# A change to a kernel

A Trainium2 kernel in Tile. Each change is traced through the code before it is run; then its result is given, and at the end why.

## The inputs

From the reference program:

~~~python
kernel_name = 'mk_sandwich_d1_jaxref_r2_320b6b'
_drawn_inputs = setup_inputs
def setup_inputs(seed: int=0):
    np.random.seed(seed)
    _w = jnp.asarray
    def _L0_attn_setup():
        import jax, jax.numpy as jnp
        import numpy as np
        D_MODEL = 512
        NUM_HEADS = 16
        HEAD_DIM = D_MODEL // NUM_HEADS
        ALPHA = 1.0
        key = jax.random.key(seed)
        ks = jax.random.split(key, 9)
        B, T, D = (2, 1024, D_MODEL)
        s = 1.0 / np.sqrt(D)
        inp = {'x': jax.random.normal(ks[0], (B, T, D), dtype=jnp.float32), 'Wq': jax.random.uniform(ks[1], (D, D), jnp.float32, -s, s), 'bq': jax.random.uniform(ks[2], (D,), jnp.float32, -s, s), 'Wk': jax.random.uniform(ks[3], (D, D), jnp.float32, -s, s), 'bk': jax.random.uniform(ks[4], (D,), jnp.float32, -s, s), 'Wv': jax.random.uniform(ks[5], (D, D), jnp.float32, -s, s), 'bv': jax.random.uniform(ks[6], (D,), jnp.float32, -s, s), 'Wo': jax.random.uniform(ks[7], (D, D), jnp.float32, -s, s), 'bo': jax.random.uniform(ks[8], (D,), jnp.float32, -s, s)}
        return inp
    _L0_attn_in = _L0_attn_setup()
    def _L0_ffn_setup():
        import jax, jax.numpy as jnp
        import numpy as np
        IN_FEATURES = 512
        ACT_BITS = 4
        def _hadamard(size: int) -> np.ndarray:
            h = np.array([[1.0]], dtype=np.float64)
            while h.shape[0] < size:
                h = np.block([[h, h], [h, -h]])
            return (h / np.sqrt(size)).astype(np.float32)
        def _quantize_activations(x, bits=ACT_BITS):
            pos = 2 ** (bits - 1) - 1
            neg = 2 ** (bits - 1)
            scale = jnp.clip(jnp.max(jnp.abs(jax.lax.stop_gradient(x)), axis=-1, keepdims=True), 1e-05) / pos
            q = jnp.clip(jnp.round(x / scale), -neg, pos) * scale
            return x + jax.lax.stop_gradient(q - x)
        def _ternary_quantize_ste(w):
            scale = jnp.clip(jnp.mean(jnp.abs(jax.lax.stop_gradient(w)), axis=1, keepdims=True), 1e-05)
            n = w / scale
            tern = jnp.where(n > 0.5, 1.0, jnp.where(n < -0.5, -1.0, 0.0))
            q = tern * scale
            return w + jax.lax.stop_gradient(q - w)
        key = jax.random.key(seed)
        k1, k2 = jax.random.split(key)
        x = jax.random.normal(k1, (8, 4096, IN_FEATURES), dtype=jnp.float32)
        bound = 1.0 / np.sqrt(IN_FEATURES)
        weight = jax.random.uniform(k2, (512, IN_FEATURES), dtype=jnp.float32, minval=-bound, maxval=bound)
        return {'x': x, 'weight': weight}
    _L0_ffn_in = _L0_ffn_setup()
    _d = {'L0_attn_x': _L0_attn_in['x'], 'L0_attn_Wq': _L0_attn_in['Wq'], 'L0_attn_bq': _L0_attn_in['bq'], 'L0_attn_Wk': _L0_attn_in['Wk'], 'L0_attn_bk': _L0_attn_in['bk'], 'L0_attn_Wv': _L0_attn_in['Wv'], 'L0_attn_bv': _L0_attn_in['bv'], 'L0_attn_Wo': _L0_attn_in['Wo'], 'L0_attn_bo': _L0_attn_in['bo'], 'L0_ffn_weight': _L0_ffn_in['weight']}
    _x0 = _d['L0_attn_x']
    _d['L0_attn_x'] = jax.random.normal(jax.random.fold_in(jax.random.key(seed), 1), (8, 1024, 512), dtype=_x0.dtype)
    del _x0
    return _d
def setup_inputs(seed=0):
    import zlib
    import numpy as np
    out = dict(_drawn_inputs(seed))
    spreads = {}
    factors = {}
    for name, (base, spread) in spreads.items():
        noise = np.random.default_rng([zlib.crc32(name.encode()), seed]).standard_normal(out[name].shape)
        drawn = base * np.exp(spread * noise) if base else spread * noise
        out[name] = jnp.asarray(drawn.astype(out[name].dtype))
    for name, factor in factors.items():
        out[name] = (out[name] * factor).astype(out[name].dtype)
    return out
~~~

## The kernel

This version passes the check below. Parts that the changes do not touch are left out, as marked.

~~~python
import math
from contextlib import ExitStack
import concourse.bass as bass
import concourse.tile as tile
from concourse import mybir
from concourse.masks import make_identity
from concourse._compat import with_exitstack
F32 = mybir.dt.float32
BF16 = mybir.dt.bfloat16
I32 = mybir.dt.int32
AF = mybir.ActivationFunctionType
ALU = mybir.AluOpType
AX = mybir.AxisListType
P = 128
B, T, D = 8, 1024, 512
H, HD = 16, 32
KD = D // P
CT = 512
NCHUNK = T // CT
TPC = CT // P
HPG = P // HD
NG = H // HPG
EPS = 1e-5
SCALE_MIN = 1e-5
QPOS = 7.0
MASKED = -3.0e38
ROUND = 12582912.0
ROOT_HD = math.sqrt(HD)
SLACK = 1.01
BAND_LIMIT = 12.5
NORM, REST = 4, 14
# ... lines 32 to 47 left out
):
    nc = tc.nc
    PSUM = bass.MemoryType.PSUM
    xf = x.rearrange("b t d -> (b t) d")
    of = out.rearrange("b t d -> (b t) d")
    const = ctx.enter_context(tc.tile_pool(name="const", bufs=1))
    ident = const.tile([P, P], F32, name="ident")
    make_identity(nc, ident)
    ident_bf = const.tile([P, P], BF16, name="ident_bf")
    nc.vector.tensor_copy(ident_bf, ident)
    neghalf = const.tile([P, TPC], F32, name="neghalf")
    nc.gpsimd.memset(neghalf, -0.5)
    round_col = const.tile([P, 1], F32, name="round_col")
    nc.gpsimd.memset(round_col, ROUND)
    half1 = const.tile([P, 1], F32, name="half1")
    nc.gpsimd.memset(half1, 0.5)
    ones = const.tile([P, P], F32, name="ones")
    nc.gpsimd.memset(ones, 1.0)
    decay_cols = const.tile([P, 2, 2], F32, name="decay_cols")
# ... lines 67 to 76 left out
    head_rows = const.tile([P, HD], BF16, name="head_rows")
# ... lines 78 to 80 left out
    bq_sb = const.tile([P, KD], F32, name="bq_sb")
    bk_sb = const.tile([P, KD], F32, name="bk_sb")
    bvT_sb = const.tile([P, KD], F32, name="bvT_sb")
    had_sb = const.tile([P, P], F32, name="had_sb")
    had0_sb = const.tile([P, P], F32, name="had0_sb")
    bqk_step = const.tile([P, 2, 2], F32, name="bqk_step")
    bo2 = const.tile([P, D], F32, name="bo2")
    allmax = const.tile([P, 1], F32, name="allmax")
    nc.gpsimd.memset(allmax, 0.0)
    ternT = const.tile([P, KD, D], BF16, name="ternT")
    wscale_row = const.tile([P, D], F32, name="wscale_row")
    def rstd_of(small, var, n, name):
        r = small.tile([P, n], F32, tag=f"rstd{n}", name=name)
        nc.gpsimd.tensor_scalar(r, var, EPS, None, ALU.add)
        nc.gpsimd.tensor_tensor(r, r, neghalf[:, :n], ALU.pow)
        return r
    def stats(small, src, name):
        st = small.tile([P, 6], F32, tag="st", name=f"st_{name}")
        mv = small.tile([P, 2], F32, tag="mv", name=f"mv_{name}")
        nc.vector.bn_stats(st, src)
        nc.vector.bn_aggr(mv, st)
        return mv
    def norm_in(pools, row0, xnT, t, name):
        xc = pools.row.tile([P, D], F32, tag="xc", name=f"xc_{name}", bufs=2)
# ... lines 105 to 108 left out
        xn = pools.row.tile([P, D], F32, tag="w", name=f"xn_{name}", bufs=1)
        nmr = pools.small.tile([P, 1], F32, tag="nmr", name=f"nmr_{name}")
# ... lines 111 to 114 left out
        pt = pools.ps_m.tile([P, KD, P], F32, tag="pm", name=f"xnT_ps_{name}")
# ... lines 116 to 119 left out
    def project(pools, name, lhs, rhs):
        ps = pools.ps_m.tile([P, D], F32, tag="pm", name=f"{name}_ps")
        for k in range(KD):
            nc.tensor.matmul(ps, lhs(k), rhs(k), start=(k == 0), stop=(k == KD - 1))
        return ps
    def project_qk(pools, which, w, bias_sb, dst, xnT, o, n):
        osl = slice(o * P, (o + 1) * P)
        ps = project(pools, f"{which}_{n}_{o}", lambda k: w[:, k, osl], lambda k: xnT[:, k, :])
        nc.scalar.activation(dst[:, o, :], ps, AF.Identity, bias=bias_sb[:, o : o + 1])
    def project_v(pools, w, v, xnT, t, n):
        tsl = slice(t * P, (t + 1) * P)
        ps = project(pools, f"v_{n}_{t}", lambda k: xnT[:, k, tsl], lambda k: w[:, k, :])
        nc.scalar.copy(v[:, t, :], ps)
    def rest(pools, n, row0, oT, warm=(0, 0, 0), last=False, made=None, homes=("wT", "qi")):
        row, small = pools.row, pools.small
        yield
        xr = row.tile([P, D], F32, tag="u3" if last else "xr", name=f"xr_{n}", bufs=1)
        nc.sync.dma_start(xr, xf[row0, :])
        if not made:
            ps = project(pools, f"o_{n}", oT, lambda k: wo_sb[:, k, :])
        yield
        if made:
            y = made()
        else:
            y = row.tile([P, D], F32, tag="y", name=f"y_{n}", bufs=2)
# ... lines 145 to 147 left out
        ca = small.tile([P, 1], F32, tag="ca", name=f"ca_{n}")
        nc.gpsimd.tensor_scalar(ca, mva[:, 0:1], ra, -1.0, ALU.mult, ALU.mult)
        yield
        x1 = row.tile([P, D], F32, tag="x1", name=f"x1_{n}", bufs=3)
        nc.vector.scalar_tensor_tensor(x1, y, ra, xr, ALU.mult, ALU.add)
        half = D // 2
        u = row.tile([P, D], F32, tag=homes[0], name=f"u_{n}", bufs=1)
# ... lines 155 to 157 left out
        w = row.tile([P, 2, 2, P], F32, tag="w", name=f"w_{n}", bufs=1)
# ... lines 159 to 161 left out
        pt = pools.ps_m.tile([P, KD, P], F32, tag="pm", name=f"wT_ps_{n}")
# ... lines 163 to 166 left out
        wT = row.tile([P, KD, P], F32, tag=homes[0], name=f"wT_{n}", bufs=1)
        nc.scalar.copy(wT, pt)
        yield
        xh = pools.ps_m.tile([P, D], F32, tag="pm", name=f"h_{n}_ps")
# ... lines 171 to 180 left out
        var = small.tile([P, 1], F32, tag="var", name=f"var_{n}")
# ... lines 182 to 184 left out
        rb = small.tile([P, 1], F32, tag="rstd1", name=f"rstd_b_{n}")
# ... lines 186 to 188 left out
        sc = small.tile([P, 1], F32, tag="sc", name=f"sc_{n}")
# ... lines 190 to 192 left out
        isc = small.tile([P, 1], F32, tag="isc", name=f"isc_{n}")
# ... lines 194 to 196 left out
        qf = row.tile([P, D], F32, tag=homes[0], name=f"qf_{n}", bufs=1)
        nc.scalar.activation(qf, xh, AF.Identity, bias=round_col, scale=isc)
        qi = row.tile([P, D], BF16, tag=homes[1], name=f"qi_{n}", bufs=1)
        nc.vector.tensor_scalar(qi, qf, ROUND, QPOS, ALU.subtract, ALU.min)
        yield
        pq = pools.ps_m.tile([P, KD, P], BF16, tag="pm", name=f"qiT_ps_{n}")
# ... lines 203 to 206 left out
        qiT = row.tile([P, KD, P], BF16, tag=homes[1], name=f"qiT_{n}", bufs=1)
# ... lines 208 to 211 left out
        y2 = row.tile(
# ... lines 213 to 218 left out
        cc = small.tile([P, 1], F32, tag="cc", name=f"cc_{n}")
        if last:
            nc.vector.tensor_scalar(mvc[:, 0:1], mvc[:, 0:1], -1.0, None, ALU.mult)
            nc.vector.scalar_tensor_tensor(cc, mvc[:, 0:1], rc, ca, ALU.mult, ALU.add)
            yield
            left, right = slice(0, half), slice(half, D)
            nc.scalar.activation(y2[:, right], y2[:, right], AF.Identity, bias=cc, scale=rc)
            nc.vector.tensor_scalar(y2[:, left], y2[:, left], rc, cc, ALU.mult, ALU.add)
            for cols in (left, right):
                nc.vector.tensor_tensor(y2[:, cols], y2[:, cols], x1[:, cols], ALU.add)
                nc.sync.dma_start(of[row0, cols], y2[:, cols])
            yield
            return
        nc.gpsimd.tensor_scalar(cc, mvc[:, 0:1], rc, -1.0, ALU.mult, ALU.mult)
        nc.gpsimd.tensor_tensor(cc, cc, ca, ALU.add)
        yield
        nc.scalar.activation(y2, y2, AF.Identity, bias=cc, scale=rc)
        nc.gpsimd.tensor_tensor(y2, y2, x1, ALU.add)
        nc.sync.dma_start(of[row0, :], y2)
        yield
    class Pools:
        pass
    class Banks:
        def __init__(self, pool):
            self.pool, self.turn, self.named = pool, 0, None
        def tile(self, shape, dtype, tag, name):
            at, self.named = self.turn if self.named is None else self.named, None
            self.turn = (at + 1) % 3
            return self.pool.tile(shape, dtype, tag=f"{tag}{at}", name=name)
    def band():
        es = ExitStack()
        pools = Pools()
        pools.row = es.enter_context(tc.tile_pool(name="row", bufs=2))
        pools.small = es.enter_context(tc.tile_pool(name="small", bufs=4))
        big = es.enter_context(tc.tile_pool(name="big", bufs=2))
        wts = es.enter_context(tc.tile_pool(name="wts", bufs=1))
        pools.ps_m = Banks(es.enter_context(tc.tile_pool(name="ps_m", bufs=1, space=PSUM)))
        ps_s = es.enter_context(tc.tile_pool(name="ps_s", bufs=1, space=PSUM))
        ps_a = es.enter_context(tc.tile_pool(name="ps_a", bufs=1, space=PSUM))
        small, row = pools.small, pools.row
        class Chunk:
            def __init__(self, at):
                self.at = at
                self.b, self.c = divmod(at, NCHUNK)
                self.n = f"{self.b}_{self.c}"
                self.made = [None, None]
        def norm_tile(ch, t):
            if t == 0:
                ch.xnT = big.tile([P, KD, CT], F32, tag="xnT", name=f"xnT_{ch.n}")
            r0 = ch.b * T + ch.c * CT + t * P
            return norm_in(pools, slice(r0, r0 + P), ch.xnT, t, f"{ch.n}_{t}")
        def norms_of(ch, which, srcs):
            ps = pools.ps_m.tile([P, CT], F32, tag="pm", name=f"n{which}_{ch.n}")
            for g, sq in enumerate(srcs):
                nc.tensor.matmul(
                    ps[g * HD : (g + 1) * HD, :], head_rows, sq, start=True, stop=True
                )
            return ps
        def largest_of(ch, which, ps):
            m = small.tile([P, 1], F32, tag=f"m{which}", name=f"m{which}_{ch.n}")
            nc.vector.tensor_reduce(m, ps, AX.X, ALU.max)
            return m
        def squares(ch, which, src):
            sq = row.tile([P, KD, CT], BF16, tag="sq", name=f"sq{which}_{ch.n}", bufs=1)
            for o in range(0, KD, 2):
                nc.scalar.activation(sq[:, o : o + 2, :], src[:, o : o + 2, :], AF.Square)
            return [sq[:, o, :] for o in range(KD)]
        HB = 2
        HW = HB * P
        class Weight:
            def __init__(self, w, name):
                self.w, self.name = w, name
                self.a11, self.a12 = w[:, :HB, :HW], w[:, HB:, :HW]
                self.a21, self.a22 = w[:, :HB, HW:], w[:, HB:, HW:]
            def combine(self):
                made = []
                for i in (1, 2, 4):
                    made.append(wts.tile([P, HB, HW], F32, name=f"{self.name}_s{i}"))
                s1, s2, s4 = made
                nc.gpsimd.tensor_tensor(s1, self.a21, self.a22, ALU.add)
                nc.gpsimd.tensor_tensor(s2, s1, self.a11, ALU.subtract)
                nc.gpsimd.tensor_tensor(s4, self.a12, s2, ALU.subtract)
                self.parts = {1: self.a11, 2: self.a12, 3: s4, 5: s1, 6: s2}
            def replace(self, engine=nc.gpsimd):
                engine.tensor_tensor(self.a21, self.a11, self.a21, ALU.subtract)
                engine.tensor_scalar(self.a22, self.a22, -1.0, None, ALU.mult)
                self.parts.update({4: self.a22, 7: self.a21})
        class Projections:
            ORDER = (1, 2, 6, 7, 5, 4, 3)
            def __init__(self, ch, before):
                self.ch, self.before, self.done, self.undrained = ch, before, 0, []
                x = ch.xnT
                self.parts = {1: x[:, :HB, :HW], 2: x[:, HB:, :HW], 3: x[:, HB:, HW:]}
                ch.qT = big.tile([P, KD, CT], F32, tag="qT", name=f"qT_{ch.n}")
                ch.kT = big.tile([P, KD, CT], F32, tag="kT", name=f"kT_{ch.n}")
                ch.v = big.tile([P, TPC, D], F32, tag="v", name=f"v_{ch.n}")
            def combine(self, which, engine=nc.gpsimd):
                x = self.ch.xnT
                b11, b12 = x[:, :HB, :HW], x[:, :HB, HW:]
                b21, b22 = x[:, HB:, :HW], x[:, HB:, HW:]
                if which == 0:
                    t = big.tile([P, KD, HB, HW], F32, tag="T", name=f"T_{self.ch.n}", bufs=1)
                    self.t = t
                    engine.tensor_tensor(t[:, 0], b12, b11, ALU.subtract)
                    engine.tensor_tensor(t[:, 1], b22, t[:, 0], ALU.subtract)
                    self.parts.update({5: t[:, 0], 6: t[:, 1]})
                elif which == 1:
                    engine.tensor_tensor(self.t[:, 2], b22, b12, ALU.subtract)
                    self.parts[7] = self.t[:, 2]
                else:
                    engine.tensor_tensor(self.t[:, 3], self.t[:, 1], b21, ALU.subtract)
                    self.parts[4] = self.t[:, 3]
            def product(self):
                kind, at = divmod(self.done, len(self.ORDER))
                self.done += 1
                which = self.ORDER[at]
                name = f"{'qkv'[kind]}{which}_{ch.n}"
                w, x = weights[kind].parts[which], self.parts[which]
                ps = pools.ps_m.tile([P, HB, HW], F32, tag="pm", name=f"{name}_ps")
                for o in range(HB):
                    osl = slice(o * P, (o + 1) * P)
                    for i in range(HB):
                        a, b = (x, w) if kind == 2 else (w, x)
                        nc.tensor.matmul(
                            ps[:, o, :], a[:, i, osl], b[:, i, :], start=(i == 0), stop=(i == HB - 1)
                        )
                self.undrained.append((kind, which, ps, name))
            def drain(self):
                ch = self.ch
                kind, which, ps, name = self.undrained.pop(0)
                dst = (ch.qT, ch.kT, ch.v)[kind]
                lo, hi = slice(0, HB), slice(HB, KD)
                left, right = slice(0, HW), slice(HW, 2 * HW)
                c11, c22 = dst[:, lo, left], dst[:, hi, right]
                c12, c21 = dst[:, lo, right], dst[:, hi, left]
                if kind == 2:
                    c12, c21 = c21, c12
                if which == 1:
                    self.u = row.tile([P, HB, HW], F32, tag="u2", name=f"u2_{name}", bufs=1)
                    if kind == 2:
                        nc.scalar.copy(self.u, ps)
                    else:
                        for o in range(HB):
                            nc.scalar.activation(
                                self.u[:, o, :],
                                ps[:, o, :],
                                AF.Identity,
                                bias=(bq_sb, bk_sb)[kind][:, o : o + 1],
                            )
                elif which == 2:
                    nc.vector.tensor_tensor(c11, ps, self.u, ALU.add)
                elif which == 6:
                    nc.vector.tensor_tensor(self.u, ps, self.u, ALU.add)
                elif which == 7:
                    self.u3 = row.tile([P, HB, HW], F32, tag="u3", name=f"u3_{name}", bufs=1)
                    if kind == 2:
                        nc.vector.tensor_tensor(self.u3, ps, self.u, ALU.add)
                    else:
                        for o in range(HB):
                            nc.vector.scalar_tensor_tensor(
                                self.u3[:, o, :],
                                ps[:, o, :],
                                bqk_step[:, kind, o : o + 1],
                                self.u[:, o, :],
                                ALU.add,
                                ALU.add,
                            )
                elif which == 5:
                    nc.vector.tensor_tensor(c22, ps, self.u3, ALU.add)
                    nc.vector.tensor_tensor(self.u, ps, self.u, ALU.add)
                elif which == 4:
                    nc.vector.tensor_tensor(c21, ps, self.u3, ALU.add)
                else:
                    nc.vector.tensor_tensor(c12, ps, self.u, ALU.add)
            def square(self):
                ch = self.ch
                self.sq = squares(ch, "k", ch.kT) if self.done >= 14 else squares(ch, "q", ch.qT)
            def bound(self):
                self.which = "q" if self.done < 14 else "k"
                self.norms = norms_of(self.ch, self.which, self.sq)
            def largest(self):
                if self.which == "q":
                    self.ch.mq = largest_of(self.ch, "q", self.norms)
                else:
                    self.ch.mk = largest_of(self.ch, "k", self.norms)
                    self.multiply()
            def multiply(self):
                ch, before = self.ch, self.before
                if ch.c:
                    mk = small.tile([P, 1], F32, tag="mkb", name=f"mkb_{ch.n}")
                    nc.vector.tensor_tensor(mk, ch.mk, before.mk, ALU.max)
                    mb = small.tile([P, 1], F32, tag="mb", name=f"mb_{ch.n}")
# ... lines 411 to 415 left out
                m2 = small.tile([P, 1], F32, tag="m2", name=f"m2_{ch.n}")
                nc.vector.tensor_tensor(m2, ch.mq, mk, ALU.mult)
                self.diag = diagonal(m2, ch.n)
            def shift(self, engine=nc.gpsimd):
                ch = self.ch
                shift = small.tile([P, 1], F32, tag="shift", name=f"shift_{ch.n}")
                nc.gpsimd.tensor_tensor(shift, spread_max(self.diag, ch.n), half1, ALU.pow)
                engine.tensor_scalar(shift, shift, -SLACK, -0.5, ALU.mult, ALU.add)
                engine.tensor_scalar(shift, shift, ROUND, None, ALU.add)
                engine.tensor_scalar(shift, shift, ROUND, None, ALU.subtract)
                ch.bias = small.tile([P, 2, 2], F32, tag="bias", name=f"bias_{ch.n}")
                engine.tensor_scalar(ch.bias, decay_cols, shift, None, ALU.add)
        class Output:
            def __init__(self, ch, half):
                x = ch.oT[half]
                self.n = f"{ch.n}_{half}"
                self.b11, self.b12 = x[:, :HB, :P], x[:, :HB, P:]
                self.b21, self.b22 = x[:, HB:, :P], x[:, HB:, P:]
                self.y = [None, None]
                ch.made[half] = self
            def combine(self, which):
                if which == 0:
                    self.t0 = row.tile([P, HB, P], F32, tag="t0", name=f"t0_{self.n}", bufs=1)
                    nc.gpsimd.tensor_tensor(self.t0, self.b12, self.b11, ALU.subtract)
                elif which == 1:
                    self.t1 = row.tile([P, HB, P], F32, tag="t1", name=f"t1_{self.n}", bufs=1)
                    nc.gpsimd.tensor_tensor(self.t1, self.b22, self.t0, ALU.subtract)
                    nc.gpsimd.tensor_tensor(self.b12, self.b22, self.b12, ALU.subtract)
                    self.parts = {
                        1: self.b11, 2: self.b21, 3: self.b22, 5: self.t0, 6: self.t1, 7: self.b12,
                    }
                else:
                    nc.vector.tensor_tensor(self.b21, self.t1, self.b21, ALU.subtract)
                    self.parts[4] = self.b21
            def products(self, *which):
                name = "_".join(map(str, which))
                ps = pools.ps_m.tile([P, 2, HW], F32, tag="pm", name=f"o{name}_{self.n}_ps")
                for at, i in enumerate(which):
                    for k in range(HB):
                        nc.tensor.matmul(
                            ps[:, at, :],
                            self.parts[i][:, k, :],
                            wo.parts[i][:, k, :],
                            start=(k == 0),
                            stop=(k == HB - 1),
                        )
                self.ps = {i: ps[:, at, :] for at, i in enumerate(which)}
            def drain(self, which):
                ps = self.ps[which]
                left, right = slice(0, HW), slice(HW, D)
                add = nc.vector.tensor_tensor
                if which in (2, 5):
                    tt = which // 5
                    self.y[tt] = row.tile(
                        [P, D], F32, tag="y", name=f"y_{self.n}_{tt}", bufs=2
                    )
                if which == 1:
                    self.u = row.tile([P, HW], F32, tag="ou", name=f"ou_{self.n}", bufs=1)
# ... lines 474 to 476 left out
                elif which == 6:
                    add(self.u, ps, self.u, ALU.add)
                    self.u3 = row.tile([P, HW], F32, tag="ou3", name=f"ou3_{self.n}", bufs=1)
# ... lines 480 to 489 left out
        def diagonal(col, n):
            diag = row.tile([P, P], F32, tag="diag", name=f"diag_{n}", bufs=1)
            nc.vector.tensor_scalar(diag, ident, col, None, ALU.mult)
            return diag
        def spread_max(diag, n):
            ps = pools.ps_m.tile([P, P], F32, tag="pm", name=f"m_ps_{n}")
            nc.tensor.matmul(ps, ones, diag, start=True, stop=True)
            m = small.tile([P, 1], F32, tag="spread", name=f"spread_{n}")
            nc.vector.tensor_reduce(m, ps, AX.X, ALU.max)
            return m
        class Unit:
            def __init__(self, ch, before, u):
                self.ch, self.before = ch, before
                self.half, self.g = divmod(u, NG)
                self.oT = ch.oT[self.half]
                self.n = f"{ch.n}_{self.half}_{self.g}"
                self.first = ch.c == 0 and self.half == 0
                self.both = None
            def keys(self, which):
                m = 2 * self.half + which
                return (self.before, TPC - 1) if m < 0 else (self.ch, m)
            PARTS = ((0, 0, 2 * P, P), (-1, 0, P, 0), (1, P, P, 3 * P))
            HALF = P // 2
            HALVES = (
                (0, 0, 0, 3), (0, 1, 1, 3), (1, 0, 2, 2), (-1, 1, 0, 2), (-1, 0, 0, 1), (1, 1, 3, 1),
            )
            def parts(self):
                return [p for p in self.PARTS if not (self.first and p[0] < 0)]
            def scores(self):
                ch, g = self.ch, self.g
                q0 = 2 * self.half * P
                hp = self.HALF
                column = {which: sc - qc for which, qc, _, sc in self.PARTS}
                for which, half, first, count in self.HALVES:
                    if self.first and which < 0:
                        continue
                    kc, at = self.keys(which)
                    k0, c0, c1 = at * P + half * hp, first * hp, (first + count) * hp
                    for hh in range(HPG):
                        hsl = slice(hh * HD, (hh + 1) * HD)
                        nc.tensor.matmul(
                            s[half * hp : (half + 1) * hp, hh, column[which] + c0 : column[which] + c1],
                            kc.kT[hsl, g, k0 : k0 + hp],
                            ch.qT[hsl, g, q0 + c0 : q0 + c1],
                            start=True,
                            stop=True,
                            skip_group_check=True,
                        )
                pr = big.tile([P, HPG, 2, 2, P], F32, tag="pr", name=f"pr_{self.n}")
                s5 = s.rearrange("p h (r o c) -> p h r o c", r=2, o=2)
                for own in range(2):
                    r0 = 1 if self.first and not own else 0
                    for h in range(2):
                        cols = slice(h * P // 2, (h + 1) * P // 2)
                        nc.scalar.activation(
                            pr[:, :, r0:, own, cols],
                            s5[:, :, r0:, own, cols],
                            AF.Exp,
                            bias=ch.bias[:, own, h : h + 1],
                        )
                self.pr = pr
            def mask(self):
                own = self.pr[:, :, :, 1, :]
                nc.gpsimd.affine_select(
                    out=own,
                    in_=own,
                    compare_op=ALU.is_ge,
                    fill=0.0,
                    base=0,
                    pattern=[[0, HPG], [0, 2], [1, P]],
                    channel_multiplier=-1,
                )
            def add_keys(self, engine=nc.gpsimd):
                self.both = big.tile([P, HPG, 2, P], F32, tag="both", name=f"both_{self.n}", bufs=1)
                pr, r0 = self.pr, 1 if self.first else 0
                engine.tensor_tensor(
                    self.both[:, :, r0:], pr[:, :, r0:, 0, :], pr[:, :, r0:, 1, :], ALU.add
                )
                if self.first:
                    nc.gpsimd.tensor_copy(self.both[:, :, 0], pr[:, :, 0, 1, :])
            def values(self):
                av = ps_a.tile([P, 2, 2 * P], F32, tag="av", name=f"av_{self.n}")
# ... lines 572 to 599 left out
            def divide(self):
                av = self.av
                nblk = 2 * P // HD
                st = row.tile([P, nblk, HD], F32, tag="st", name=f"sumT_{self.n}", bufs=1)
                nc.vector.transpose(st.rearrange("p b c -> p (b c)"), av[:, 1, :])
                rc = small.tile([P, nblk], F32, tag="rc", name=f"rc_{self.n}")
                nc.vector.reciprocal(rc, st[:, :, 0])
                rn = row.tile([P, nblk, HD], F32, tag="st", name=f"rn_{self.n}", bufs=1)
                nc.vector.transpose(rn, rc.unsqueeze(2).to_broadcast([P, nblk, HD]))
                nc.vector.tensor_tensor(
                    self.oT[:, self.g, :], av[:, 0, :], rn.rearrange("p b c -> p (b c)"), ALU.mult
                )
        s = ps_s.tile([P, HPG, 4 * P], F32, name="s")
# ... lines 613 to 615 left out
        WARM = {1: (24, 2, 6), 2: (0, 2, 6), 3: (8, 2, 4), 4: (8, 2, 0), 5: (8, 2, 0)}
        LEFT = TPC + 2
        def start_rest(ch, t):
            left = TPC * (len(chunks) - ch.at) - t
            half, tt = divmod(t, 2)
            oT = ch.oT[half]
            r0 = ch.b * T + ch.c * CT + t * P
            return rest(
                pools,
                f"{ch.n}_{t}",
                slice(r0, r0 + P),
                lambda k: oT[:, k, tt * P : (tt + 1) * P],
                WARM.get(left, (0, 0, 0)),
# ... lines 629 to 632 left out
        def bank(at):
            pools.ps_m.named = at
        x0 = big.tile([P, TPC, D], F32, tag="pr", name="x0")
# ... lines 636 to 639 left out
            next(g)
        wq_sb, wk_sb, wv_sb, wf_sb = load_weights(wts, big)
        weights = [Weight(w, n) for w, n in ((wq_sb, "wq"), (wk_sb, "wk"), (wv_sb, "wv"))]
        wo = Weight(wo_sb, "wo")
        warm = ps_a.tile([P, 2, 2 * P], F32, tag="av", name="warm")
        for i in range(16):
            nc.tensor.matmul(warm[:, 0, :P], ones, ones, start=True, stop=True)
        ch = chunks[0]
        ch.xnT = big.tile([P, KD, CT], F32, tag="xnT", name=f"xnT_{ch.n}")
        first = Projections(ch, None)
        made = []
        def made_of(t):
            mv = stats(small, x0[:, t, :], f"x0_{t}")
            made.append((mv, rstd_of(small, mv[:, 1:2], 1, f"rstd_x0_{t}")))
        def normalised(t):
            mv, r = made[t]
            xn = row.tile([P, D], F32, tag="x1", name=f"xn_{ch.n}_{t}", bufs=3)
            nc.vector.tensor_scalar(xn, x0[:, t, :], mv[:, 0:1], r, ALU.subtract, ALU.mult)
            made[t] = xn
        def transposed(t):
            pt = pools.ps_m.tile([P, KD, P], F32, tag="pm", name=f"xnT_ps_{ch.n}_{t}")
            for k in range(KD):
                nc.tensor.transpose(pt[:, k, :], made[t][:, k * P : (k + 1) * P], ident)
            nc.scalar.copy(ch.xnT[:, :, t * P : (t + 1) * P], pt)
        def squares_of(dst, blocks, cols):
            nc.scalar.activation(dst[:, blocks, cols], ch.qT[:, blocks, cols], AF.Square)
        made_of(0)
        made_of(1)
        normalised(0)
        made_of(2)
        normalised(1)
        made_of(3)
        normalised(2)
        transposed(0)
        prep = prepare(pools, wf_sb)
        def go(*which):
            for t in which:
                next(ahead_norms[t])
        for t in range(TPC):
            if t == 0:
                go(0, 1)
            elif t == 1:
                go(0, 2)
            elif t == 3:
                go(1, 3, 2)
            project_v(pools, wv_sb, ch.v, ch.xnT, t, ch.n)
            if t == 0:
                transposed(1)
                normalised(3)
                transposed(2)
                weights[1].combine()
            elif t == 1:
                transposed(3)
                prepare_q(wq_sb)
                weights[1].replace()
                nc.gpsimd.tensor_tensor(bqk_step[:, 0], bq_sb[:, HB:], bq_sb[:, :HB], ALU.subtract)
                nc.gpsimd.tensor_tensor(bqk_step[:, 1], bk_sb[:, HB:], bk_sb[:, :HB], ALU.subtract)
            elif t == 2:
                go(0)
                for kind in range(3):
                    first.combine(kind, nc.vector)
            else:
                weights[0].combine()
                weights[0].replace()
                next(prep)
        kinds = len(Projections.ORDER)
        first.done = kinds
        for i in range(kinds):
            first.product()
            first.drain()
            if i in (0, 2, 4):
                go((1, 2, 3)[i // 2])
            elif i in (1, 3):
                go((2, 3)[i // 2])
            next(prep)
        sqk = squares(ch, "k", ch.kT)
        first.done = 0
        sqq = row.tile([P, KD, CT], BF16, tag="sq", name=f"sqq_{ch.n}", bufs=1)
        for i in range(kinds):
            first.product()
            first.drain()
            if i == 1:
                ch.mk = largest_of(ch, "k", norms_of(ch, "k", sqk))
            elif i == 4:
                squares_of(sqq, slice(0, HB), slice(0, HW))
            elif i == 5:
                squares_of(sqq, slice(HB, KD), slice(0, CT))
            if i == 0:
                next(prep)
        squares_of(sqq, slice(0, HB), slice(HW, CT))
        weights[2].combine()
        weights[2].replace()
        bank(1)
        next(prep)
        bank(2)
        next(prep)
        bank(1)
        ch.mq = largest_of(ch, "q", norms_of(ch, "q", [sqq[:, o, :] for o in range(KD)]))
        first.multiply()
        bank(0)
        next(prep)
        bank(2)
        go(3)
        bank(1)
        first.shift(nc.vector)
        next(prep)
        def steps(gen, count):
            for _ in range(count):
                if gen is not None:
                    next(gen)
        def ahead(gens):
            held = None
            for g in gens:
                next(g)
                if held:
                    yield held
                held = g
            yield held
            while True:
                yield None
        norms_due = ahead(norm_tile(ch, t) for ch in chunks[2:] for t in range(TPC))
        rests_due = ahead(start_rest(ch, t) for ch in chunks for t in range(TPC))
        held, one, two = 0, 1, 2
        unit = None
        rest_a = rest_b = None
        for at, ch in enumerate(chunks[:-1]):
            before = chunks[at - 1] if ch.c else None
            nxt = chunks[at + 1]
            proj = Projections(nxt, ch if nxt.c else None)
            ch.oT = [
                big.tile([P, NG, 2 * P], F32, tag="oT", name=f"oT_{ch.n}_{half}")
                for half in range(2)
            ]
            for u in range(0, 2 * NG, 2):
                pair = u % NG == 0
                out = chunks[at - 1 if u == 0 else at].made[1 if u == 0 else 0] if pair else None
                if at == u == 0:
                    norm = next(norms_due)
                    steps(norm, 1)
                new = Unit(ch, before, u)
                new.scores()
                if at == u == 0:
                    proj.combine(0, nc.vector)
                if unit:
                    unit.values()
                    unit.divide()
                if out:
                    out.combine(1)
                unit = new
                steps(rest_a, 1)
                unit.mask()
                unit.add_keys()
                bank(one)
                proj.product()
                proj.drain()
                if u >= 4:
                    proj.square()
                if at or u:
                    norm = next(norms_due)
                    steps(norm, 1)
                bank(two)
                proj.product()
                proj.drain()
                rest_b = rest_a
                bank(held)
                steps(rest_b, 1)
                steps(norm, 1)
                if u == 0:
                    if at:
                        proj.combine(0)
                    proj.combine(1)
                rest_a = next(rests_due) if at or u >= 4 else None
                bank(one)
                if out:
                    out.products(1, 2)
                    steps(rest_a, 1)
                    out.drain(1)
                    out.drain(2)
                    bank(held)
                    steps(rest_b, 1)
                    out.combine(2)
                    steps(rest_b, 1)
                    bank(two)
                    out.products(6, 7)
                    out.drain(6)
                    out.drain(7)
                    bank(one)
                    out.products(4, 5)
                    out.drain(4)
                    steps(rest_a, 1)
                    out.drain(5)
                    bank(held)
                    steps(norm, 1)
                    bank(two)
                    out.products(3)
                    out.drain(3)
                else:
                    if not pair:
                        proj.product()
                        proj.drain()
                    steps(rest_a, 1)
                    bank(two)
                    steps(rest_b, 1)
                    if pair:
                        bank(held)
                        steps(norm, 1)
                    steps(rest_a, 1)
                new = Unit(ch, before, u + 1)
                new.scores()
                if u >= 4:
                    bank(held)
                    proj.bound()
                late = at == 0 and u < NG
                if not late:
                    unit.values()
                if u >= 4:
                    held, one, two = one, two, held
                bank(held)
                proj.product()
                if late:
                    unit.values()
                if not out:
                    steps(rest_b, 1)
                if u >= 4:
                    proj.largest()
                new.mask()
                if not pair:
                    bank(one)
                    steps(norm, 1)
                steps(rest_a, 1)
                proj.drain()
                new.add_keys()
                steps(rest_b, 1)
                if u < 6:
                    unit.divide()
                bank(two)
                if not pair:
                    proj.product()
                    proj.drain()
                if u == 6:
                    unit.divide()
                unit = new
                if u == 6:
                    bank(held)
                    steps(rest_a, 1)
                    bank(one)
                    proj.product()
                    bank(two)
                    proj.shift()
                    proj.drain()
                    bank(held)
                    proj.product()
                    proj.drain()
                    bank(two)
                    held, two = two, held
                elif pair:
                    steps(rest_a, 1)
                    bank(one)
                    proj.product()
                    proj.drain()
                    bank(two)
                    held, one, two = two, held, one
                else:
                    bank(one)
                    steps(rest_a, 1)
                    bank(held)
                    proj.product()
                    proj.drain()
                    bank(one)
                    held, one, two = one, two, held
                steps(rest_a, 1)
                steps(rest_b, 1)
                steps(rest_a, 2)
                if u == 0:
                    proj.combine(2)
                if not pair and (at, u) < (len(chunks) - 2, 6):
                    Output(ch, u // NG).combine(0)
                if at == 0 and u == 0:
                    wo.combine()
                elif at == 0 and u == 2:
                    wo.replace()
                    nc.gpsimd.tensor_tensor(bo2[:, HW:], bo2[:, HW:], bo2[:, :HW], ALU.subtract)
                elif at == len(chunks) - 2 and u == 4:
                    nc.sync.dma_start(wo_sb, woT.rearrange("(k p) d -> p k d", p=P))
                    nc.gpsimd.tensor_tensor(bo2[:, HW:], bo2[:, HW:], bo2[:, :HW], ALU.add)
        ch, before = chunks[-1], chunks[-2]
        ch.oT = [
            big.tile([P, NG, 2 * P], F32, tag="oT", name=f"oT_{ch.n}_{half}") for half in range(2)
        ]
        new = Unit(ch, before, 0)
        new.scores()
        unit.values()
        unit.divide()
        unit = new
        steps(rest_a, 1)
        new = Unit(ch, before, 1)
        new.scores()
        unit.mask()
        rest_b, rest_a = rest_a, next(rests_due)
        bank(held)
        steps(rest_b, 1)
        bank(one)
        steps(rest_a, 1)
        bank(two)
        steps(rest_b, 1)
        steps(rest_a, 1)
        unit.values()
        steps(rest_b, 1)
        new.mask()
        unit.divide()
        unit = new
        for u in range(2, 2 * NG, 2):
            late, rest_b, rest_a = rest_b, rest_a, next(rests_due)
# ... lines 953 to 958 left out
            unit.mask()
            bank(held)
            steps(rest_b, 1)
            bank(one)
# ... lines 963 to 971 left out
            steps(late, 1)
            bank(held)
            steps(rest_b, 1)
            unit.values()
# ... lines 976 to 982 left out
            elif u == 4:
                bank(held)
                okm = spread_max(diag, "all")
                nc.vector.tensor_scalar(ok, okm, (BAND_LIMIT / SLACK) ** 2, None, ALU.is_le)
# ... lines 987 to 994 left out
        for step in order.split():
            if step[1:]:
                bank((held, one, two)[int(step[1:])])
            next(tails[step[0]])
        es.close()
    def general():
        es = ExitStack()
        pools = Pools()
        pools.row = es.enter_context(tc.tile_pool(name="g_row", bufs=2))
        pools.small = es.enter_context(tc.tile_pool(name="g_small", bufs=4))
        big = es.enter_context(tc.tile_pool(name="g_big", bufs=2))
        pools.ps_m = es.enter_context(tc.tile_pool(name="g_ps_m", bufs=3, space=PSUM))
        ps_s = es.enter_context(tc.tile_pool(name="g_ps_s", bufs=2, space=PSUM))
        ps_a = es.enter_context(tc.tile_pool(name="g_ps_a", bufs=1, space=PSUM))
        small, row = pools.small, pools.row
        gw = es.enter_context(tc.tile_pool(name="g_w", bufs=1))
# ... lines 1011 to 1014 left out
        decay = big.tile([P, T], F32, name="decay", bufs=1)
# ... lines 1016 to 1031 left out
        def attention(ib, qT, kTs, vs):
            nb = ib + 1
            width = nb * P
            qsl = slice((ib % TPC) * P, (ib % TPC + 1) * P)
            sums = small.tile([P, H], F32, tag="sums", name=f"g_sums_{ib}")
            av = ps_a.tile([P, NG, P], F32, tag="av", name=f"g_av_{ib}")
            for g in range(NG):
                prs = []
                mx = small.tile([P, HPG], F32, tag="mx", name=f"g_mx_{ib}_{g}")
                for hh in range(HPG):
                    hsl = slice(hh * HD, (hh + 1) * HD)
                    s = ps_s.tile([P, T], F32, tag="s", name=f"g_s_{ib}_{g}_{hh}")
                    for c in range(ib // TPC + 1):
                        w = min(CT, width - c * CT)
                        nc.tensor.matmul(
                            s[:, c * CT : c * CT + w],
                            qT[hsl, g, qsl],
                            kTs[c][hsl, g, :w],
# ... lines 1050 to 1052 left out
                    pr = row.tile([P, T], F32, tag="pr", name=f"g_pr_{ib}_{g}_{hh}", bufs=5)
# ... lines 1054 to 1074 left out
                for jb in range(nb):
                    pt = pools.ps_m.tile([P, HPG, P], F32, tag="pm", name=f"g_pT_ps_{ib}_{g}_{jb}")
                    for hh in range(HPG):
                        nc.tensor.transpose(pt[:, hh, :], prs[hh][:, jb * P : (jb + 1) * P], ident)
                    prT = row.tile([P, HPG, P], F32, tag="prT", name=f"g_prT_{ib}_{g}_{jb}", bufs=3)
# ... lines 1080 to 1090 left out
            rsw = row.tile([P, H, HD], F32, tag="rsw", name=f"g_rsw_{ib}", bufs=1)
            nc.vector.tensor_copy(rsw, sums.unsqueeze(2).to_broadcast([P, H, HD]))
            rp = pools.ps_m.tile([P, NG, P], F32, tag="pm", name=f"g_rp_{ib}")
# ... lines 1094 to 1101 left out
            rn = row.tile([P, NG, P], F32, tag="rn", name=f"g_rn_{ib}", bufs=1)
            nc.scalar.copy(rn, rp)
            oT = row.tile([P, NG, P], F32, tag="oT", name=f"g_oT_{ib}", bufs=2)
            nc.vector.tensor_tensor(oT, av, rn, ALU.mult)
            return oT
        with tc.For_i(0, B, 1) as b:
            kTs, vs = [], []
            for c in range(NCHUNK):
                n = f"g_{c}"
                xnT = big.tile([P, KD, CT], F32, tag="xnT", name=f"xnT_{n}", bufs=1)
                for t in range(TPC):
                    row0 = bass.ds(b * T + (c * CT + t * P), P)
                    for _ in norm_in(pools, row0, xnT, t, f"{n}_{t}"):
                        pass
                qT = big.tile([P, KD, CT], F32, tag="qT", name=f"qT_{n}", bufs=1)
                kT = big.tile([P, KD, CT], F32, tag="kT", name=f"kT_{n}")
                v = big.tile([P, TPC, D], F32, tag="v", name=f"v_{n}")
# ... lines 1119 to 1133 left out
    def load_weight(w, name, dma, pool, tag=None, whole=True):
        s = pool.tile([P, KD, D], F32, name=name, **({"tag": tag} if tag else {}))
        if whole:
            dma.dma_start(s, w.rearrange("(k p) d -> p k d", p=P))
            return s
        for k in range(KD):
            dma.dma_start(s[:, k, :], w[k * P : (k + 1) * P, :])
        return s
    wo_sb = const.tile([P, KD, D], F32, name="wo_sb")
    def load_weights(wts, big):
        wv_sb = load_weight(wvT, "wv_sb", nc.scalar, wts, whole=False)
        nc.scalar.dma_start(bk_sb, bk)
        nc.scalar.dma_start(bq_sb, bq)
        wk_sb = load_weight(wkT, "wk_sb", nc.sync, wts)
        wq_sb = load_weight(wqT, "wq_sb", nc.sync, wts)
        wf_sb = load_weight(wf, "wf_sb", nc.sync, big, "pr")
        nc.sync.dma_start(wo_sb, woT.rearrange("(k p) d -> p k d", p=P))
        nc.sync.dma_start(bvT_sb, bv.rearrange("(k p) -> p k", p=P))
        nc.sync.dma_start(bo2, bo.partition_broadcast(P))
        nc.sync.dma_start(had_sb, had[0:P, 0:P])
        return wq_sb, wk_sb, wv_sb, wf_sb
    def prepare_q(wq_sb, bias=True):
        for k in range(KD):
            nc.scalar.mul(wq_sb[:, k, :], wq_sb[:, k, :], 1.0 / ROOT_HD)
        if bias:
            nc.gpsimd.tensor_scalar(bq_sb, bq_sb, 1.0 / ROOT_HD, None, ALU.mult)
    def prepare(pools, wf_sb):
        row, w = pools.row, wf_sb
        ws = const.tile([P, KD], F32, name="wscale")
        below = row.tile([P, D], F32, tag="y", name="absolute", bufs=2)
# ... lines 1164 to 1166 left out
        hi = const.tile([P, KD], F32, name="wscale_hi")
        lo = const.tile([P, KD], F32, name="wscale_lo")
        nc.vector.tensor_scalar(hi, ws, 0.5, None, ALU.mult)
        nc.vector.tensor_scalar(lo, ws, -0.5, None, ALU.mult)
        diag = row.tile([P, KD, P], F32, tag="xr", name="wdiag", bufs=1)
        belows, terns = {}, {}
        yield
        def less(k):
            below = row.tile([P, D], F32, tag="y", name=f"below_{k}", bufs=2)
            nc.vector.tensor_scalar(below, w[:, k, :], lo[:, k : k + 1], None, ALU.is_lt)
            belows[k] = below
        def ternary(k):
            tern = row.tile([P, D], BF16, tag=("qi", "st")[k % 2], name=f"tern_{k}", bufs=1)
            nc.vector.scalar_tensor_tensor(
                tern, w[:, k, :], hi[:, k : k + 1], belows[k], ALU.is_gt, ALU.subtract
            )
            nc.vector.tensor_scalar(
                diag[:, k, :], ident, ws[:, k : k + 1], 1.0 / QPOS, ALU.mult, ALU.mult
            )
            terns[k] = tern
        def transposed(k):
            pt = pools.ps_m.tile([P, KD, P], BF16, tag="pm", name=f"ternT_ps_{k}")
            for i in range(KD):
                nc.tensor.transpose(pt[:, i, :], terns[k][:, i * P : (i + 1) * P], ident_bf)
            nc.vector.tensor_copy(ternT[:, :, k * P : (k + 1) * P], pt)
# ... lines 1192 to 1206 left out
        bvw = row.tile([P, D], F32, tag="wT", name="bvw", bufs=1)
        nc.gpsimd.tensor_scalar(bvw, wo_sb[:, 0, :], bvT_sb[:, 0:1], None, ALU.mult)
        for k in range(1, KD):
            more = row.tile([P, D], F32, tag="y2", name=f"bvw_{k}", bufs=2)
# ... lines 1211 to 1217 left out
        pr = pools.ps_m.tile([P, D], F32, tag="pm", name="wscale_ps")
# ... lines 1219 to 1221 left out
        ps = pools.ps_m.tile([P, D], F32, tag="pm", name="bo2_ps")
# ... lines 1223 to 1225 left out
        pt = pools.ps_m.tile([P, 2, KD, P], BF16, tag="pm", name="ternT_ps_2")
# ... lines 1227 to 1235 left out
    ok = const.tile([P, 1], I32, name="ok")
# ... lines 1237 to 1241 left out
def _hadamard(size):
    import numpy as np
    h = np.array([[1.0]], dtype=np.float64)
    while h.shape[0] < size:
        h = np.block([[h, h], [h, -h]])
    return (h / np.sqrt(size)).astype(np.float32)
def kernel(**inputs):
# ... lines 1249 to 1267 left out
    for name, a in given.items():
        a = np.ascontiguousarray(a)
        arrays[f"in_{name}"] = a
        args.append(
            nc.dram_tensor(f"in_{name}", a.shape, mybir.dt.from_np(a.dtype), kind="ExternalInput").ap()
        )
    args.append(nc.dram_tensor("out_0", (B, T, D), F32, kind="ExternalOutput").ap())
# ... lines 1275 to 1279 left out
~~~

## The check

Each version is built for the chip and then run in the instruction-level simulator with its race detector on. The run must end, and the outputs must be finite and agree with the reference within bounds. A version can fail by a data race, a semaphore race, a deadlock, NaN or inf, wrong values, a read of memory that it has not written, or a refusal by the build. The simulator fills memory that was never written with NaN and refuses most reads of bytes that still belong to an earlier tile. Tile gives a tile its slot at its first write; tiles of one tag take their slots in the order in which the code first writes them, while other ready work may be reordered; a deadlock over slots is found when the kernel is built.

## Change 1, to the kernel above

~~~diff
--- before.py
+++ after.py
@@ -304,7 +304,7 @@
                 engine.tensor_scalar(self.a22, self.a22, -1.0, None, ALU.mult)
                 self.parts.update({4: self.a22, 7: self.a21})
         class Projections:
-            ORDER = (1, 2, 6, 7, 5, 4, 3)
+            ORDER = (1, 2, 6, 7, 5, 3, 4)
             def __init__(self, ch, before):
                 self.ch, self.before, self.done, self.undrained = ch, before, 0, []
                 x = ch.xnT
@@ -840,9 +840,6 @@
                     steps(rest_a, 1)
                     bank(two)
                     steps(rest_b, 1)
-                    if pair:
-                        bank(held)
-                        steps(norm, 1)
                     steps(rest_a, 1)
                 new = Unit(ch, before, u + 1)
                 new.scores()
@@ -863,7 +860,7 @@
                 if u >= 4:
                     proj.largest()
                 new.mask()
-                if not pair:
+                if not out:
                     bank(one)
                     steps(norm, 1)
                 steps(rest_a, 1)
~~~

### Trace

1. The diff.
- Hunk 1: `ORDER` becomes `(1, 2, 6, 7, 5, 3, 4)`. It touches the order of `product`/`drain`, the quadrants of `ch.qT`, `ch.kT`, `ch.v`, the tags `u2` and `u3`, and the weight and x parts 3 and 4.
- Hunk 2: the `if pair: bank(held); steps(norm, 1)` block is removed from the no-`out` branch. It touches a `pm` bank and `xnT`.
- Hunk 3: `if not pair:` becomes `if not out:` before `bank(one); steps(norm, 1)`. It touches `pm{one}`.

2. Is the combination arithmetic kept? `drain` for 5 runs `add`s `c22 = ps + u3` and then `u = ps + u`. Product 3 falls to the `else`: `c12 = ps + u`. Product 4 is `c21 = ps + u3`. Neither changes `u` or `u3`, so either order gives the same quadrants.

3. Do `u2` and `u3` (one slot each) survive? `u3` is written at 7 and last read at 4, now the seventh drain. The next `u3` is written at the following kind's 7, index 3. `u2` is last read at 3, index 5, before the next kind's product 1. Both fit.

4. Are the operands there? x part 3 is set in `__init__`, and weight part 3 is `s4` from `combine`. Part 4 needs `combine(2)` and `replace`. In steady state `combine(2)` comes at the end of u=0, where `done` is 4; index 6 is reached in u=2. The prologue runs `first.combine(kind, nc.vector)` for all three kinds beforehand. The operands exist.

5. Hunks 2 and 3: when is a pair without `out`? `out` is None at at=0, u=0, since `chunks[-1].made[1]` is still None. At u=4 `made[0]` was set by `Output(ch, 0).combine(0)` at the end of u=2; for u=0 with at≥1, `made[1]` was set after u=6. So only at=0, u=0 differs.

6. At that trip the norm steps are one at the start, one after `bank(held)`, and now one after `new.mask()`: three, as before. `bank(one)` was last filled by a product drained at once. `proj.product()` in `held` precedes the moved step, and its drain follows, in another bank. The next use of `one` is the pair tail's product, after the step. `norm_in` is partly left out, so its exact bank use per yield is not settled here; the printed counts agree.

7. Who else depends on positions in `ORDER`? Steady state: products reach 4 after u=0, 10 after u=2, 14 after u=4. `square` at u=4 runs with `done` 11, beyond q's seven. At u=6 it runs with 15, beyond k's fourteen. Whole kinds are finished, so those reads stand.

8. The prologue's k loop squares `ch.kT` after all seven drains, so `sqk` stands too. The q loop is different: it squares by index.
- `elif i == 4: squares_of(sqq, slice(0, HB), slice(0, HW))` reads c11, written at i=1 by product 2. Covered.
- `elif i == 5: squares_of(sqq, slice(HB, KD), slice(0, CT))` reads `ch.qT[:, 2:4, 0:512]`, which is c21 (`dst[:, hi, left]`) plus c22.

9. Are c21 and c22 written by then? i=0..4 drain 1, 2, 6, 7, 5, and 5 writes c22. Formerly i=5 drained 4 and wrote c21. Now i=5 drains 3, writing c12 = `qT[:, 0:2, 256:512]`. c21 = `qT[:, 2:4, 0:256]` is written only at i=6, after the squaring has been issued in code order.

10. Could those bytes hold something? `qT` is the first tile of tag `qT` in `big`, and no earlier line writes that region. Dependencies follow code order, so the later write of c21 is ordered after the Square as a write after a read; it does not feed it. The read therefore meets 2×256 columns on each partition that nothing has written, filled with NaN.

11. Downstream, `norms_of(ch, "q", ...)` would carry them into `ch.mq`, `multiply` and the exponent's bias. The later `squares_of(sqq, slice(0, HB), slice(HW, CT))` covers c12 only and repairs nothing.

12. Weighing: hunks 2 and 3 close on the printed counts, and the steady loop tolerates the new order. The prologue's i=5 Square is certain to precede the write of c21 on every schedule. The first failure expected is that read of never-written SBUF; NaN would be the nearest alternative label.

Verdict before the run: it reads memory that it has not written, or goes out of bounds (chance of passing: 3 in 100).

### Result

The version read memory that it had not written, or went out of bounds.

~~~text
RuntimeError: Attempt to read data for sbuf tensor qT_0_0_171 (id: 35) accessed memory that's partially uninitialized
~~~

## Trying a fix

Steps 8 to 10 found this fault. The message's `qT_0_0_171` is `ch.qT` of chunk `0_0`, and its partly uninitialised bytes are step 9's c21, `qT[:, 2:4, 0:256]`. The prologue's squares must follow the new `ORDER`: right columns at `i == 5`, c21 after the loop.

~~~diff
--- before.py
+++ after.py
@@ -724,8 +724,8 @@
                 squares_of(sqq, slice(0, HB), slice(0, HW))
             elif i == 5:
-                squares_of(sqq, slice(HB, KD), slice(0, CT))
+                squares_of(sqq, slice(0, KD), slice(HW, CT))
             if i == 0:
                 next(prep)
-        squares_of(sqq, slice(0, HB), slice(HW, CT))
+        squares_of(sqq, slice(HB, KD), slice(0, HW))
         weights[2].combine()
         weights[2].replace()
~~~

Product 5 has written c22 and product 3 has written c12 before the Square at `i == 5`; product 4 has written c21 before the Square after the loop. With c11 at `i == 4`, the three calls cover all of `sqq` once, before `norms_of` reads it. No tile or bank is added. The remaining risk is the moved norm step, whose generator is partly left out; its count of three holds, so a pass is likely. Chance of passing: 92 in 100.

The patched version passed the check.

The run confirms that moving the c21 Square behind the seventh drain closes the fault; the patched version was not run on a chip. It is a cure: the three calls square every quadrant of `ch.qT` once, each after its drain. The swapped `ORDER` and the moved norm step stay. What it gives up is only the place of two Squares. Hunks 2 and 3 passed along with it, but no run tested them alone.

## Why change 1 failed

The deciding rule comes from the stated check: an activation such as this Square may not read bytes that nothing has written. Before the change these lines were protected by position alone: product 4 was sixth in `ORDER`, so c21 was drained just ahead of the Square placed at that index, and c12 was left for the call after the loop.

The fault would be there on a chip too: by the code, a quarter of the squares would come from whatever SBUF held, and they feed `ch.mq` and the softmax shift. How far the output would be off depends on those bytes. Not run on a chip.

The trace in hindsight. The forecast before the first run was right. Step 9 decided it, by listing which quadrant each drain has written at i=5; step 10 drew the consequence. Both hold. The patched version keeps the swapped `ORDER` and the moved norm step, so its pass agrees with the conclusions of steps 2 to 8. Step 6 rested partly on the left-out body of `norm_in`, and the pass agrees with its count of steps.

To carry over. When the order in which pieces of a tile are produced changes, look for consumers placed by loop index rather than by the piece's name, and list which pieces are written at each such index.
